# A change to a kernel

A Trainium2 kernel in raw Bass. Each change is traced through the code before it is run; then its result is given, and at the end why.

## The inputs

The reference program's inputs, by name, type and shape:

~~~text
x: float32 [2, 1024, 256]
ctx_1024: float32 [2, 77, 256]
fside_1x16xSxS2_0: float32 [1, 16, 1024, 77]
mask_Bx1x1xS2_ff0: float32 [2, 1, 1, 77]
L0_attn_Wq: float32 [256, 256]
L0_attn_Wk: float32 [256, 256]
L0_attn_Wv: float32 [256, 256]
L0_attn_Wff: float32 [256, 256]
L0_attn_bff: float32 [256]
L0_xattn_Wq: float32 [256, 1024]
L0_xattn_Wk: float32 [256, 1024]
L0_xattn_Wv: float32 [256, 1024]
L0_xattn_Wo: float32 [1024, 256]
L0_xattn_bo: float32 [256]
L0_ffn_ln_g: float32 [256]
L0_ffn_ln_b: float32 [256]
L0_ffn_attn_w: float32 [256, 256]
L0_ffn_attn_b: float32 [256]
L0_ffn_gate_w: float32 [256, 8]
L0_ffn_w1: float32 [8, 256, 1024]
L0_ffn_b1: float32 [8, 1024]
L0_ffn_w2: float32 [8, 1024, 256]
L0_ffn_b2: float32 [8, 256]
L0_ffn_next_w: float32 [256, 256]
L0_ffn_next_b: float32 [256]
L1_attn_adj_rows: int32 [32768]
L1_attn_adj_cols: int32 [32768]
L1_attn_adj_vals: float32 [32768]
L1_attn_wq: float32 [256, 64]
L1_attn_wk: float32 [256, 64]
L1_attn_wv_w: float32 [256, 256]
L1_attn_wv_b: float32 [256]
L1_attn_qkv_w: float32 [256, 1536]
L1_attn_out_w: float32 [512, 256]
L1_attn_out_b: float32 [256]
L1_attn_conv_w: float32 [8, 1, 33, 1]
L1_xattn_Wq: float32 [256, 1024]
L1_xattn_Wk: float32 [256, 1024]
L1_xattn_Wv: float32 [256, 1024]
L1_xattn_Wo: float32 [1024, 256]
L1_ffn_Wg: float32 [8, 256, 256]
L1_ffn_Wu: float32 [8, 256, 256]
L1_ffn_Wd: float32 [8, 256, 256]
L1_ffn_Wr: float32 [256, 8]
L1_ffn_temperature: float32 [1]
~~~

## The kernel

This version passes the check below. Parts that the changes do not touch are left out, as marked.

~~~python
import math
from contextlib import ExitStack
import numpy as np
import concourse.bass as bass
from concourse import mybir
F32 = mybir.dt.float32
F32R = mybir.dt.float32r
BF16 = mybir.dt.bfloat16
I32 = mybir.dt.int32
ALU = mybir.AluOpType
ACT = mybir.ActivationFunctionType
AX = mybir.AxisListType.X
class Signal:
    def __init__(self, sem, raised=0):
        self.sem, self.raised, self.base, self.step = sem, raised, raised, 1
    def up(self):
        self.raised += self.step
        return self.sem, self.step
    def take(self, step):
        self.base, self.step = self.raised, step
# ... lines 21 to 27 left out
    def wait_ge(self, signal, n):
        self.wait_value(signal, signal.base + n * signal.step)
# ... lines 30 to 33 left out
    def step(self, ins, signal=None):
        signal = signal or self.order
        ins.then_inc(*signal.up())
        self.wait_ge(signal, signal.count)
# ... lines 38 to 45 left out
        orders = [self.lasting() for _ in range(5)]
        self.pe, self.dve, self.act, self.pool, self.sp = [
            Engine(e, o) for e, o in zip((nc.tensor, nc.vector, nc.scalar, nc.gpsimd, nc.sync), orders)]
        self.orders = orders
        self.ends, self.stages, self.begin = [], 0, self.lasting()
    def lasting(self, step=1):
        return self.idle.pop(0).take(step)
    def semaphore_for(self, step=1):
# ... lines 54 to 56 left out
    def signals(self, n, step=1):
        return [self.semaphore_for(step) for _ in range(n)]
    def landing(self):
        return self.semaphore_for(16)
# ... lines 61 to 81 left out
    def sb(self, c, name, shape, dt=F32):
        self.places[name] = self.nc.sbuf_base
        return c.enter_context(self.nc.sbuf_tensor(name, shape, dt))
    def over(self, name, first, skip, shape, dt=F32R):
        return self.nc.alloc_sbuf_tensor_at(name, shape, dt, offset=self.places[first] + skip)
def mm(pe, o, l, r, first=True, last=True):
    return pe.e.matmul(o, l, r, start=first, stop=last, skip_group_check=True)
def tt(v, o, a, b, op):
    return v.e.tensor_tensor(o, a, b, op)
def ts(v, o, a, s1, s2, op0, op1):
    if op1 is None:
        return v.e.tensor_scalar(o, a, s1, None, op0)
    return v.e.tensor_scalar(o, a, s1, s2, op0, op1)
def sst(v, o, a, s, b, op0, op1):
    return v.e.scalar_tensor_tensor(out=o, in0=a, scalar=s, in1=b, op0=op0, op1=op1)
# ... lines 97 to 100 left out
def dma(q, o, i):
    return q.e.dma_start(raw(o), raw(i))
# ... lines 103 to 112 left out
        self.K = K
        nc, sb = K.nc, K.sb
# ... lines 115 to 169 left out
        ins = ts(v, self.PL[:, 2:3], self.PL[:, 0:1], 64.0, None, ALU.is_lt, None)
# ... lines 171 to 175 left out
        ins = ts(v, self.PL[:, 2:3], self.PL[:, 2:3], 2.0 ** 100, None, ALU.mult, None)
# ... lines 177 to 194 left out
        ins = ts(v, self.GP[:, 1:2], self.PL[:, 0:1], -log4, 95 * log4, ALU.mult, ALU.add)
# ... lines 196 to 258 left out
    def send(self, g, n=1, lots=4):
        for _ in range(n):
            k = self.sent
            if k < 256 and k // 64 < lots:
                self.sent += 1
                g.wait_ge(self.ready_dve, k // 64 + 1)
                g.wait_ge(self.zero_out, 17)
                if k:
                    g.wait_ge(self.added[(k - 1) % 2], (k - 1) // 2 + 1)
                g.e.indirect_dma_start(self.adj, bass.IndirectOffsetOnAxis(ap=self.IXE[:, k:k + 1], axis=0),
                                       self.EE[:, k:k + 1], None,
                                       compute_op=ALU.add).then_inc(*self.added[k % 2].up())
def transposed(K, pe, src, k, bk, done):
    pe.e.transpose(K.bank(bk)[:, 0:128], src[:, k, 0:128], K.ident[:, :])
    pe.e.transpose(K.bank(bk)[:, 128:256], src[:, k, 128:256], K.ident[:, :]).then_inc(*done.up())
def halves(ap):
    return ap.rearrange("p (c n) -> p c n", c=2)
# ... lines 276 to 287 left out
    SA = K.SA
    for i in range(16):
        before(i)
        ins = v.e.bn_stats(SA[:, i, 0:6], K.X[:, i, :])
    v.step(ins)
    for i in range(16):
        ins = v.e.bn_aggr(SA[:, i, 6:8], SA[:, i, 0:6])
# ... lines 295 to 300 left out
def standard(K, v, i, dst):
    return v.e.tensor_scalar(dst, K.X[:, i, :], K.SA[:, i, 6:7], K.SA[:, i, 8:9], ALU.subtract, ALU.mult)
def stage_a(K, block):
    A, X, XT, ident, bank = K.A, K.X, K.XT, K.ident, K.bank
    pe, v, s, g, sp = K.pe, K.dve, K.act, K.pool, K.sp
    c = ExitStack()
    sb = K.sb
# ... lines 308 to 340 left out
    xt_pe, xt_act, prep_pe, prep_act, prep_dve, prepv_pe, prepv_act = K.signals(7)
    smax_pe, smax_dve, mrow_dve, mrow_pe, mt_act, st_pe, st_act, pv_pe = K.signals(8)
    cx_in, ct_pe, ct_act = K.landing(), K.semaphore_for(), K.semaphore_for()
    ou_act, sel_pe, rb_dve, rq_dve, out_pe, out_dve, var_dve, sd_act, norm_done, xn_pe, xn_act = K.signals(11)
# ... lines 345 to 395 left out
        step = 4
# ... lines 397 to 464 left out
        elif job[0] in ("st", "xt", "prep", "prep_v", "turn", "ctx", "m") or job[0] == "sums":
# ... lines 466 to 479 left out
        free = {}
# ... lines 481 to 484 left out
        for _ in range(16):
# ... lines 486 to 680 left out
        S, parts = ((QS, (0, 1, 0)), (KS, (2, 2, 3)))[part % 2]
# ... lines 682 to 687 left out
        cols = slice(512 * half, 512 * half + 512)
# ... lines 689 to 769 left out
        g.step(g.e.affine_select(out=ident[:, :], in_=ident[:, :], compare_op=ALU.not_equal, fill=1.0, base=0,
                                 pattern=[[-1, 128]], channel_multiplier=1), ident_pool)
# ... lines 772 to 778 left out
        g.step(g.e.affine_select(out=sel[:, :].rearrange("p (a b) -> p a b", a=4),
                                 in_=sel[:, :].rearrange("p (a b) -> p a b", a=4),
                                 compare_op=ALU.not_equal, fill=1.0, base=-16, pattern=[[-32, 4], [0, 32]],
                                 channel_multiplier=1), sel_pool)
# ... lines 783 to 881 left out
    def __init__(self, K, WQ, WK, WV=None, WO=None):
# ... lines 883 to 892 left out
def stage_ctx(K, block, pre, scale, W, gate=None):
    A, X, XT, CT, bank = K.A, K.X, K.XT, K.CT, K.bank
    pe, v, s, g, sp = K.pe, K.dve, K.act, K.pool, K.sp
# ... lines 896 to 898 left out
    def sb(c, name, shape, area=None):
        if first:
            return K.sb(c, name, shape)
        area = area or ROOM
        size = 4 * math.prod(shape[1:])
        area[1] += -(-size // 32) * 32
        return K.over(name, area[0], area[1] - -(-size // 32) * 32, shape, F32)
# ... lines 906 to 933 left out
    kp_pe, kp_copy, vp_pe, vp_act, wt_pe, wt_dve, wt_act, m_pe, m_dve, m_act = K.signals(10)
    u_pe, u_dve, u_act, s_pe, sub_dve, max_dve, exp_act, p_dve, turn_pe, turn_act = K.signals(10)
    wo_pe, y_dve, yb_dve, bm_pool, xt_pe, xt_act, xl_dve, var_dve, sd_act = K.signals(9)
# ... lines 937 to 1036 left out
        free = {}
# ... lines 1038 to 1387 left out
class Shares:
    def __init__(self, K):
        W = K.over("c_WS", "LS", 0, [128, 2, 2, 2, 128])
        self.WS = [[W[:, w, part, :, :] for part in range(2)] for w in range(2)]
        self.W0, self.act, self.dve = K.W0, K.lasting(), K.lasting()
        self.XT = K.XT
# ... lines 1394 to 1406 left out
    def coarse_x(self, s, k, h):
        cols = slice(512 * h, 512 * h + 512)
        s.e.copy(self.XV[0][:, k, cols], self.XT[:, k, cols]).then_inc(*self.x_act.up())
    def fine_x(self, v, k, h):
        cols = slice(512 * h, 512 * h + 512)
        v.wait_ge(self.x_act, 2 * k + h + 1)
        tt(v, self.XV[1][:, k, cols], self.XT[:, k, cols], self.XV[0][:, k, cols].bitcast(F32), ALU.subtract).then_inc(*self.x_dve.up())
def stage_c(K, block):
    A, X, XT, ident, bank = K.A, K.X, K.XT, K.ident, K.bank
    pe, v, s, g, sp = K.pe, K.dve, K.act, K.pool, K.sp
    E = K.edges
    c = ExitStack()
    sb = K.sb
# ... lines 1420 to 1440 left out
    XH = [K.coarse[:, k, :] for k in range(2)]
# ... lines 1442 to 1454 left out
    wo_pe, wo_dve, var_dve, sd_act, norm_done, stat_dve, xt_pe, xt_act = K.signals(8)
    W = 32
# ... lines 1457 to 1584 left out
    ROOTS = (slice(0, 8), *(slice(t, t + 1) for t in range(8, 16)))
    def turn_bank(t):
        return 7 if t < 8 else 6 + t % 2
# ... lines 1588 to 1596 left out
    def tensor(_):
        K.behind(pe)
        free = {}
# ... lines 1600 to 1602 left out
        def product(w, P, bk, src):
# ... lines 1604 to 1609 left out
            parts = [(W, part, k) for k in range(2) for W, part in (
# ... lines 1611 to 1614 left out
        for job in jobs:
            kind, *a = job
            if kind == "prep_k":
                P, half = a
# ... lines 1619 to 1633 left out
            elif kind == "s":
                w, j = a
                P = w // 2
# ... lines 1637 to 1652 left out
            elif kind == "st":
                w, kt = a
                P, t = w // 2, 8 * w + kt
                bk = 2 + 2 * (t % 2)
                cols = slice(kt * 128, kt * 128 + 128)
# ... lines 1658 to 1701 left out
            elif kind in ("prep_v", "prep_w"):
# ... lines 1703 to 1706 left out
                cols = slice(512 * h, 512 * h + 512)
# ... lines 1708 to 1712 left out
                else:
# ... lines 1714 to 1716 left out
                    parts = [(x[:, k, tile], W, k) for k in range(2) for x, W in (
# ... lines 1718 to 1743 left out
    def vector(_):
        K.behind(v)
        for job in jobs:
            kind, *a = job
            if kind == "fine":
                P, w = a
                K.shares.fine(v, P, w)
            elif kind == "split_v":
                h, = a
                cols = slice(512 * h, 512 * h + 512)
                v.wait_ge(wvh_act, h + 1)
                tt(v, WVS[1][:, :, cols], W0.WV[:, :, cols], WVS[0][:, :, cols].bitcast(F32), ALU.subtract).then_inc(*wvl_dve.up())
            elif kind == "prep_k":
                P, half = a
                cols = slice(half * 512, half * 512 + 512)
# ... lines 1759 to 1823 left out
            elif kind == "norm":
# ... lines 1825 to 1828 left out
                v.e.bn_aggr(K.SA[:, t, 6:8], K.SA[:, t, 0:6]).then_inc(*stat_dve.up())
    def scalar(_):
        K.behind(s)
        for job in jobs:
            kind, *a = job
            if kind == "coarse":
                P, w = a
                if P and w:
                    s.wait_ge(k_pe, 2 * P)
                elif P:
                    s.wait_ge(q_pe, 2 * P)
# ... lines 1840 to 1842 left out
            elif kind == "split_v":
                h, = a
                cols = slice(512 * h, 512 * h + 512)
                s.e.copy(WVS[0][:, :, cols], W0.WV[:, :, cols]).then_inc(*wvh_act.up())
            elif kind == "prep_k":
                P, half = a
                cols = slice(half * 512, half * 512 + 512)
                s.wait_ge(k_pe, nth[job])
                if P > 1:
                    s.wait_ge(st_pe, 16 * (P - 1))
                s.e.copy(KH[P % 2][:, cols], bank(prep_bank(P, True))).then_inc(*kh_act.up())
# ... lines 1854 to 1884 left out
            elif kind == "turn_x":
# ... lines 1886 to 1891 left out
                s.e.copy(halves(K.LS[:, kt % 4, :]), halves(bank(x_bank(b, kt))[:, 0:256])).then_inc(*xv_act.up())
# ... lines 1893 to 1898 left out
            elif kind == "root":
                r, = a
                s.wait_ge(var_dve, r + 1)
                s.e.activation(K.SA[:, ROOTS[r], 9], K.SA[:, ROOTS[r], 7], ACT.Sqrt,
                               bias=K.epsc[:, 0:1]).then_inc(*sd_act.up())
            elif kind == "turn":
                t, = a
                s.wait_ge(xt_pe, t + 1)
                s.e.copy(XT[:, :, t * 128:t * 128 + 128], halves(bank(turn_bank(t))[:, 0:256])).then_inc(*xt_act.up())
# ... lines 1908 to 1933 left out
    def sync(_):
        K.behind(sp)
        for job in jobs:
# ... lines 1937 to 1973 left out
            elif kind == "recip":
# ... lines 1975 to 1980 left out
                for h in range(2):
                    dma(sp, RB[w % 2][64 * h:64 * h + 64, :],
                        rdram[64 * h:64 * h + 64, :].rearrange("p k -> (p k)").rearrange("(o n) -> o n", o=1).broadcast_to(
# ... lines 1984 to 1986 left out
def row(K, name, n=256):
    return K.A[name].rearrange("(o d) -> o d", o=1).broadcast_to([128, n])
class Consts:
    def __init__(self, K):
        self.CR = K.over("f_CR", "LS", 0, [84, 128], F32)
        self.AW = K.over("f_AW", "LS", 512, [128, 2, 256], F32)
        self.cr_in, self.aw_in = K.lasting(16), K.lasting(16)
    def load(self, sp, A):
        for place, name in ((slice(0, 64), "L0_ffn_b1"), (slice(64, 80), "L0_ffn_b2")):
            dma(sp, self.CR[place, :], A[name].rearrange("e (f p) -> (e f) p", p=128)).then_inc(*self.cr_in.up())
        for place, name in ((slice(80, 82), "L0_ffn_ln_g"), (slice(82, 84), "L0_ffn_ln_b")):
            dma(sp, self.CR[place, :], A[name].rearrange("(f p) -> f p", p=128)).then_inc(*self.cr_in.up())
        dma(sp, self.AW[:, :, :], A["L0_ffn_attn_w"].rearrange("(c p) n -> p c n", p=128)).then_inc(*self.aw_in.up())
def stage_f(K, block):
    A, X, XT, bank = K.A, K.X, K.XT, K.bank
# ... lines 2002 to 2055 stand in the diff
                yield "wt", w, j
        for n in range(12, 16):
            yield "xt", n
        for j in range(2):
# ... lines 2060 to 2133 stand in the diff
            elif kind == "wt":
# ... lines 2135 to 2143 stand in the diff
                        ins = pe.e.transpose(bank(K.ahead.wt_bank(w, j))[:, 256 * q + 128 * k:256 * q + 128 * k + 128],
                                             K.ahead.WA[:, k, 512 * w + 128 * p:512 * w + 128 * p + 128], K.ident[:, :])
                ins.then_inc(*wt_pe.up())
    def vector(_):
        K.behind(v)
# ... lines 2149 to 2155 stand in the diff
        v.step(v.e.reciprocal(SA[:, :, 8], SA[:, :, 9]))
# ... lines 2157 to 2163 stand in the diff
            if kind == "a":
                t, = a
# ... lines 2166 to 2188 stand in the diff
                if r:
# ... lines 2190 to 2221 stand in the diff
        v.wait_ge(wt_pe, 2)
        v.e.tensor_copy(*K.ahead.turned(1, 0)).then_inc(*K.ahead.wt_dve.up())
        v.wait_ge(xt_act, 16)
        for m in range(2):
            ins = landmarks(m, 6, 8)
        ins.then_inc(*xl_dve.up())
        v.wait_ge(wt_pe, 4)
        v.e.tensor_copy(*K.ahead.turned(1, 1)).then_inc(*K.ahead.wt_dve.up())
    def landmarks(m, first, last):
        a, b = 8 * m + first, 8 * m + last
        return v.e.tensor_reduce(K.ahead.XL[:, :, 8 * a:8 * b],
                                 XT[:, :, 128 * a:128 * b].rearrange("p c (m l) -> p c m l", l=16), AX, ALU.add)
    def scalar(_):
        K.behind(s)
        s.e.activation(SA[:, :, 9], SA[:, :, 7], ACT.Sqrt, bias=K.epsc[:, 0:1]).then_inc(*sd_act.up())
        s.wait_ge(cc_dve, 1)
        for job in jobs:
            kind, *a = job
            if kind == "turn":
# ... lines 2241 to 2265 stand in the diff
                s.wait_ge(var_dve, r + 1)
                s.e.activation(by_half[:, :, es, 9], by_half[:, :, es, 7], ACT.Sqrt, bias=K.epsc[:, 0:1]).then_inc(*root_act.up())
            elif kind == "xt":
                n, = a
                i = tiles[n]
                s.wait_ge(xt_pe, n + 1)
                s.e.copy(XT[:, :, i * 128:i * 128 + 128], halves(bank(xt_bank(n))[:, 0:256])).then_inc(*xt_act.up())
            elif kind == "wt_copy":
                w, j = a
                s.wait_ge(wt_pe, 2 * j + w + 1)
# ... lines 2276 to 2292 stand in the diff
            if e == 3:
                K.ahead.load(sp, A, ahead_in)
    K.run(block, tensor, vector, scalar, gpsimd, sync)
    c.close()
class Ahead:
    def __init__(self, K, c, WO):
        sb = K.sb
# ... lines 2300 to 2303 left out
        self.TT = sb(c, "d_TT", [128, 8, 160])
        self.VBB = sb(c, "d_VBB", [128, 256])
        self.OBB = sb(c, "d_OBB", [128, 256])
        self.XL = sb(c, "d_XL", [128, 2, 128])
        self.WT = [WO[:, 4 * w:4 * w + 4, :] for w in range(2)]
# ... lines 2309 to 2315 stand in the diff
    def load(self, sp, A, landed):
        for name, W in (("L1_attn_qkv_w", self.WA[:, :, :]), ("L1_attn_wv_w", self.WVW[:, :, :]),
                        ("L1_attn_out_w", self.WOUT[:, :, :]), ("L1_attn_wq", self.WQK[:, :, 0:64]),
                        ("L1_attn_wk", self.WQK[:, :, 64:128])):
            dma(sp, W, A[name].rearrange("(c p) n -> p c n", p=128)).then_inc(*landed.up())
        dma(sp, self.TT[:, :, :], A["conv_toeplitz"]).then_inc(*landed.up())
        dma(sp, self.VBB[:, :], row(self.K, "L1_attn_wv_b")).then_inc(*landed.up())
        dma(sp, self.OBB[:, :], row(self.K, "L1_attn_out_b")).then_inc(*landed.up())
def stage_d(K, block, W1, tiles):
    A, X, XT, bank = K.A, K.X, K.XT, K.bank
    pe, v, s, g, sp = K.pe, K.dve, K.act, K.pool, K.sp
    adj = K.edges.adj
    H = K.ahead
# ... lines 2329 to 2331 left out
    sb = K.sb
    VV = sb(c, "d_VV", [128, 8, 512])
    EN = sb(c, "d_EN", [128, 16, 256])
# ... lines 2335 to 2343 left out
    M = {n: sb(c2, "d_" + n, [128, 4, 64]) for n in ("AT", "z", "zT", "xzT", "t", "I4", "W3", "W2")}
# ... lines 2345 to 2353 left out
    WQ, WK, WV, WO = tiles
# ... lines 2355 to 2358 left out
    WT, wt_act, wt_dve = H.WT, H.wt_act, H.wt_dve
# ... lines 2360 to 2362 left out
    a2_pe, a2s_dve, a2e_act, a2_dve, col_pe, rm_dve, rmt_pe, inv_dve, sc_pe, sc_dve, at_pe, at_dve, z0_dve = K.signals(13)
# ... lines 2364 to 2367 left out
    o_pe, o_act, o_dve, e_pe, eb_dve, en_dve, en_pool, et_pe, et_act = K.signals(9)
# ... lines 2369 to 2394 left out
    def schedule():
# ... lines 2396 to 2432 left out
        for half in range(2):
            for p in range(4):
                yield "o", half, p
# ... lines 2436 to 2454 left out
        elif job[0] in ("e", "et", "qk", "adj"):
            place[job] = {"e": 0, "et": 2, "qk": 4, "adj": 6}[job[0]] + job[1] % 2
    def low(i):
        return bank(i)[:, 0:256].rearrange("p (a n) -> p a n", n=64)
    def high(i):
# ... lines 2460 to 2466 stand in the diff
        def product(o, left, right, done):
            for p in range(4):
                for h in range(2):
                    rows = slice(64 * h, 64 * h + 64)
                    ins = mm(pe, o[rows, p, :], left[rows, p, :], right[rows, p, :])
            ins.then_inc(*done.up())
        for job in jobs:
# ... lines 2474 to 2484 left out
            elif kind == "a2":
                pe.wait_ge(l_act, 2)
                for bp in range(8):
                    b, p = divmod(bp, 4)
                    for h in range(2):
                        rows = slice(64 * h, 64 * h + 64)
# ... lines 2491 to 2493 left out
            elif kind == "v":
                i, = a
                for k in range(2):
                    ins = mm(pe, bank(bk), XT[:, k, 128 * i:128 * i + 128], WA[:, k, 1024:1536], k == 0, k == 1)
                ins.then_inc(*v_pe.up())
                free[bk] = [(v_act, i + 1)]
            elif kind == "m":
                w, k = a
                pe.wait_ge(wt_dve if w else wt_act, 2)
# ... lines 2503 to 2515 left out
            elif kind == "rm":
# ... lines 2517 to 2519 left out
                pe.e.transpose(bank(2)[0:1, 128:256], RM[:, 1:2], K.ident[:, :]).then_inc(*rmt_pe.up())
# ... lines 2521 to 2617 left out
            elif kind == "o":
                half, p = a
# ... lines 2620 to 2633 left out
                ins.then_inc(*o_pe.up())
# ... lines 2635 to 2674 left out
    def vector(_):
# ... lines 2676 to 2682 left out
        for job in jobs:
# ... lines 2684 to 2780 left out
                v.e.tensor_copy(M["W2"][:, :, :], low(2)).then_inc(*w2_dve.up())
            elif kind == "o":
                half, p = a
# ... lines 2784 to 2817 left out
    def scalar(_):
        K.behind(s)
        for job in jobs:
# ... lines 2821 to 2867 left out
            elif kind == "o":
                half, p = a
# ... lines 2870 to 2914 left out
class Gate:
    def __init__(self, K, EN, VB, al):
        self.K, self.EN, self.VB, self.al, self.SG = K, EN, VB, al, K.LS
        self.NM = K.stt[:, 0, 0:4]
    def signals(self):
        K = self.K
        self.sig_act, self.sq_act, self.dif_dve, self.mul_dve, self.mul_pool, self.mix_dve, self.mix_stat = K.signals(7)
        self.sd_act, self.rs_dve, self.x_act, self.x_dve, self.xt_pe, self.xt_act = K.signals(6)
    def mixed(self, engine, i):
        engine.wait_ge(self.mul_pool if i % 2 else self.mul_dve, i // 2 + 1)
    def vector(self, n):
        v, EN, X, SA, al = self.K.dve, self.EN, self.K.X, self.K.SA, self.al
# ... lines 2927 to 2945 left out
    ROOTS = (slice(0, 4), slice(4, 16))
    def roots_dve(self, r):
        v, SA = self.K.dve, self.K.SA
        tiles = self.ROOTS[r]
# ... lines 2950 to 2964 left out
    def roots_act(self, r):
        s, SA = self.K.act, self.K.SA
        tiles = self.ROOTS[r]
# ... lines 2968 to 2970 left out
        s, X = self.K.act, self.K.X
# ... lines 2972 to 2991 left out
class Experts:
    def __init__(self, K, tiles):
        WQ, WK, WV, WO = [t[:, :, :].rearrange("p a n -> p (a n)") for t in tiles]
# ... lines 2995 to 3014 left out
def stage_h(K, block, out):
    A, X, XT, SA, bank = K.A, K.X, K.XT, K.SA, K.bank
    pe, v, s, g, sp = K.pe, K.dve, K.act, K.pool, K.sp
    Q = K.experts
    c = ExitStack()
    sb = K.sb
    WH = sb(c, "h_WH", [128, 8, 3, 2, 256], F32R)
    WL = sb(c, "h_WL", [128, 8, 3, 2, 256], F32R)
    XH = [sb(c, f"h_XH{i}", [128, 2, 512], F32R) for i in range(2)]
    XLo = [sb(c, f"h_XL{i}", [128, 2, 512], F32R) for i in range(2)]
    HH = [sb(c, f"h_HH{i}", [128, 2, 512], F32R) for i in range(2)]
    HL = [sb(c, f"h_HL{i}", [128, 2, 512], F32R) for i in range(2)]
# ... lines 3027 to 3035 left out
    up_pe, silu_act, pr_dve, hh_act, hl_dve, down_pe, acc_dve = K.signals(7)
    var_dve, sd_act, nm_dve, x_dve, x_act = K.signals(5)
# ... lines 3038 to 3074 left out
    def tensor(_):
        K.behind(pe)
        for job in jobs:
# ... lines 3078 to 3080 left out
            elif kind == "up":
                n, = a
                tb, e = divmod(n, 8)
                for i in range(2):
                    for w in range(2):
# ... lines 3086 to 3090 left out
                        parts = [(W, x, k) for k in range(2) for W, x in ((WH, XH), (WL, XH), (WH, XLo))]
# ... lines 3092 to 3094 left out
            elif kind == "down":
# ... lines 3096 to 3099 left out
                for i in range(4):
# ... lines 3101 to 3104 left out
                    parts = [(h, W, k) for k in range(2) for h, W in ((HH, WH), (HH, WL), (HL, WH))]
# ... lines 3106 to 3254 left out
        g.step(g.e.affine_select(out=LT[:, :, :], in_=LT[:, :, :], compare_op=ALU.is_ge, fill=1.0, base=0, pattern=[[-1, 8], [1, 8]],
                          channel_multiplier=0), lt_pool)
# ... lines 3257 to 3270 left out
def build(nc, A, out):
    with ExitStack() as ctx:
        K = Kernel(nc, ctx, A)
        PS = ctx.enter_context(nc.psum_tensor("PS", [128, 4096], F32))
        K.bank = lambda i, n=1: PS[:, 512 * i:512 * (i + n)]
        K.X = K.sb(ctx, "X", [128, 16, 256])
        K.XT = K.sb(ctx, "XT", [128, 2, 2048])
        K.ident = K.sb(ctx, "ident", [128, 128])
        K.epsc = K.sb(ctx, "epsc", [128, 1])
        K.onesf = K.sb(ctx, "onesf", [128, 128])
        K.ZB = K.sb(ctx, "ZB", [128, 256])
        K.stt = K.sb(ctx, "stt", [128, 4, 16])
        K.LS = K.sb(ctx, "LS", [128, 4, 256])
        K.SA = K.sb(ctx, "SA", [128, 16, 10])
        K.CT = K.sb(ctx, "CT", [128, 2, 154])
        K.EE = K.sb(ctx, "e_EE", [128, 256])
        K.IXE = K.sb(ctx, "e_IX", [128, 256], I32)
        parts = ExitStack()
        K.HL = [K.sb(parts, f"a_{n}", [128, 1024], F32R) for n in ("QH", "QL", "KH", "KL")]
        QH, QL, KH, KL = [t[:, :].bitcast(F32) for t in K.HL]
        K.W0 = Weights(K, (QH, QL), (KH, KL))
        ectx = ExitStack()
        K.edges = Edges(K, ectx)
        with nc.Block() as block:
# ... lines 3295 to 3309 left out
            WQ, WK, WV = [K.sb(last, "g_" + n, [128, 2, 1024]) for n in ("WQ", "WK", "WV")]
            WO = K.sb(last, "g_WO", [128, 8, 256])
# ... lines 3312 to 3324 left out
def kernel(**inputs):
# ... lines 3326 to 3329 left out
    for name in inputs:
        if name in _UNUSED:
            continue
        if name == "L1_attn_conv_w":
# ... lines 3334 to 3339 left out
            A["conv_toeplitz"] = nc.dram_tensor("in_conv", a.shape, F32, kind="ExternalInput").ap()
# ... lines 3341 to 3354 left out
~~~

## The check

Each version is built for the chip and then run in the instruction-level simulator with its race detector on. The run must end, and the outputs must be finite and agree with the reference within bounds. A version can fail by a data race, a semaphore race, a deadlock, NaN or inf, wrong values, a read of memory that it has not written, or a refusal by the build. The simulator fills memory that was never written with NaN and refuses most reads of bytes that still belong to an earlier tile.

## Change 1, to the kernel above

~~~diff
--- before.py
+++ after.py
@@ -2002,54 +2002,78 @@
     pe, v, s, g, sp = K.pe, K.dve, K.act, K.pool, K.sp
     c = ExitStack()
     sb = K.sb
-    GT = sb(c, "f_GT", [128, 2, 2048])
-    NW = sb(c, "f_NW", [128, 2, 256])
+    GH = [sb(c, f"f_GH{i}", [128, 2, 2, 128], F32R) for i in range(3)]
+    GL = [sb(c, f"f_GL{i}", [128, 2, 2, 128], F32R) for i in range(3)]
     AB = sb(c, "f_AB", [128, 256])
     NBB = sb(c, "f_NB", [128, 256])
     W1 = [sb(c, f"f_W1{i}", [128, 2, 1024]) for i in range(2)]
     W2 = [sb(c, f"f_W2{i}", [128, 8, 256]) for i in range(2)]
-    HT = [sb(c, f"f_HT{i}", [128, 8, 256]) for i in range(2)]
-    YT = [sb(c, f"f_YT{i}", [128, 2, 256]) for i in range(2)]
+    W1L = [K.over(f"f_W1L{i}", f"f_W1{i}", 0, [128, 2, 1024]) for i in range(2)]
+    W2L = [K.over(f"f_W2L{i}", f"f_W2{i}", 0, [128, 8, 256]) for i in range(2)]
+    W1H = [K.over(f"f_W1H{i}", "a_QH", 8192 * i, [128, 2, 1024]) for i in range(2)]
+    W2H = [K.over(f"f_W2H{i}", "a_QH", 16384 + 8192 * i, [128, 8, 256]) for i in range(2)]
+    NW = sb(c, "f_NW", [128, 2, 256])
+    NWL = K.over("f_NWL", "f_NW", 0, [128, 2, 256])
+    NWH = sb(c, "f_NWH", [128, 2, 256], F32R)
+    HT = [sb(c, f"f_HT{i}", [128, 2, 256]) for i in range(4)]
+    HTL = [K.over(f"f_HTL{i}", f"f_HT{i}", 0, [128, 2, 256]) for i in range(4)]
+    HTH = [sb(c, f"f_HTH{i}", [128, 2, 256], F32R) for i in range(4)]
+    YTH = [sb(c, f"f_YTH{i}", [128, 2, 256], F32R) for i in range(2)]
+    YTL = [sb(c, f"f_YTL{i}", [128, 2, 256], F32R) for i in range(2)]
     TN = sb(c, "f_TN", [128, 4, 256])
     TM = sb(c, "f_TM", [128, 4, 256])
+    FM = sb(c, "f_FM", [128, 4, 256])
     CC = sb(c, "f_CC", [128, 84])
     CR, AW = K.consts.CR, K.consts.AW
     cr_in, aw_in = K.consts.cr_in, K.consts.aw_in
-    rows_in, nw_in, ahead_in = [K.landing() for _ in range(3)]
+    rows_in, next_in, nw_in, ahead_in = [K.landing() for _ in range(4)]
     w1_in = [K.landing() for _ in range(2)]
     w2_in = [K.landing() for _ in range(2)]
     cc_pe, cc_dve, sd_act, n_dve, nt_pe, nt_act = K.signals(6)
-    a_pe, a_dve, at_dve, gt_pe, gt_act = K.signals(5)
-    h_pe, h_act, y_pe, y_dve, o_pe, o_dve, gelu_act, sum_dve = K.signals(8)
+    a_pe, a_dve, at_dve, gt_pe, gt_act, gl_dve = K.signals(6)
+    w1h_act, w1l_dve, w2h_act, w2l_dve, nwh_act, nwl_dve = K.signals(6)
+    h_pe, h_act, hh_act, hl_dve, y_pe, yh_act, yl_dve, o_pe, o_dve, gelu_act, sum_dve = K.signals(11)
     var_dve, root_act, x_dve, xt_pe, xt_act, xl_dve, wt_pe = K.signals(7)
-    gt_pair = [GT[:, k, :].rearrange("p (m t) -> p m t", m=2) for k in range(2)]
     SA = K.SA
     by_half = SA[:, :, :].rearrange("p (m e) n -> p m e n", m=2)
+    x_pair = X[:, :, :].rearrange("p (m e) d -> p m e d", m=2)
     tiles = [e + 8 * m for e in range(8) for m in range(2)]
     LATE = (slice(0, 6), slice(6, 8))
     def schedule():
-        for i in range(20):
-            if i < 16:
-                yield "turn", i
-            if 2 <= i < 18:
-                yield "a", i - 2
-            if i >= 4:
-                yield "turn_g", i - 4
-        for e in range(8):
-            n = 0
-            for f in range(8):
-                yield "h", e, f
-                if e == 7:
-                    yield "xt", f
-            for d in range(2):
-                yield "y", e, d
-                if e == 7:
-                    yield "xt", 8 + 2 * d
-                    yield "xt", 9 + 2 * d
-            if e == 6:
+        for kind, i in (("turn", 0), ("turn", 1), ("turn", 2), ("a", 0), ("turn", 3), ("a", 1), ("turn_g", 0), ("a", 2),
+                        ("turn_g", 1), ("a", 3), ("turn_g", 2), ("turn_g", 3)):
+            yield kind, i
+            if kind == "turn_g" and i in (1, 3):
+                yield "split1", 0, i // 2
+        for P in range(34):
+            e, p = divmod(P, 4)
+            if P == 1:
+                yield "split_n",
+            if P < 32:
+                yield "h", P
+                if e < 6:
+                    i = 2 * e + 4
+                    for kind, n in ((("turn", i),), (("a", i), ("turn", i + 1)), (("turn_g", i), ("a", i + 1)),
+                                    (("turn_g", i + 1),))[p]:
+                        yield kind, n
+                if p < 2:
+                    yield "split2", e, p
+                elif e < 7:
+                    yield "split1", e + 1, p - 2
+            if P == 32:
+                yield "marks", 0
+            if P >= 2:
+                yield "y", P - 2
+            if P == 33:
+                yield "marks", 1
+            if p == 2 and e:
+                yield "o", e - 1
+            if P == 26:
                 yield "root", 0
-            for m in range(2):
-                yield "o", e, m
+            if 29 <= P < 33:
+                for n in range(3):
+                    yield "xt", 3 * (P - 29) + n
+        yield "o", 7
         yield "root", 1
         for j in range(2):
             for w in range(2):
@@ -2060,74 +2084,98 @@
             yield "wt_copy", 0, j
     jobs = list(schedule())
     def xt_bank(n):
-        return 7 if n < 12 else (7, 0, 1, 2)[n - 12]
+        return (0, 1, 2, 6)[n - 12] if n > 11 else 5 + n % 2
+    def turn_bank(i):
+        return 5 if i > 3 else (0, 1, 2, 7)[i]
+    def a_bank(i):
+        return 6 if i > 3 else (4, 5, 6, 3)[i]
+    def back_bank(i):
+        return 5 if i > 3 else (0, 1, 4, 7)[i]
+    def cols(i):
+        return slice(128 * tiles[i], 128 * tiles[i] + 128)
+    def gated(G, i):
+        return G[i // 2 % 3][:, :, i % 2, :]
     def tensor(_):
         K.behind(pe)
         pe.wait_ge(cr_in, 4)
-        pe.e.transpose(bank(0)[:, 0:84], CR[:, :], K.ident[0:84, 0:84]).then_inc(*cc_pe.up())
+        pe.e.transpose(bank(5)[:, 0:84], CR[:, :], K.ident[0:84, 0:84]).then_inc(*cc_pe.up())
         for job in jobs:
             kind, *a = job
             if kind == "turn":
                 i, = a
                 pe.wait_ge(n_dve, i + 1)
-                if i > 1:
-                    pe.wait_ge(nt_act, 2 * (i - 1))
-                transposed(K, pe, TN, i % 4, 2 + i % 2, nt_pe)
+                if i > 4 and i % 2:
+                    pe.wait_ge(nt_act, 2 * i)
+                elif i > 4:
+                    pe.wait_ge(gl_dve, i)
+                transposed(K, pe, TN, i % 4, turn_bank(i), nt_pe)
             elif kind == "a":
                 t, = a
-                bk = 4 + t % 2
                 pe.wait_ge(nt_act, 2 * (t + 1))
                 pe.wait_ge(aw_in, 1)
-                if t > 1:
-                    pe.wait_ge(a_dve, t - 1)
-                mm(pe, bank(bk)[:, 0:256], XT[:, 0, 128 * t:128 * t + 128], AW[:, 0, :], True, False)
-                mm(pe, bank(bk)[:, 0:256], XT[:, 1, 128 * t:128 * t + 128], AW[:, 1, :], False, True).then_inc(*a_pe.up())
+                if t > 4:
+                    pe.wait_ge(a_dve, t)
+                o = bank(a_bank(t))[:, 0:256]
+                mm(pe, o, XT[:, 0, cols(t)], AW[:, 0, :], True, False)
+                mm(pe, o, XT[:, 1, cols(t)], AW[:, 1, :], False, True).then_inc(*a_pe.up())
             elif kind == "turn_g":
                 t, = a
                 pe.wait_ge(at_dve, t + 1)
-                if t > 1:
-                    pe.wait_ge(gt_act, t - 1)
-                transposed(K, pe, TM, t % 4, 6 + t % 2, gt_pe)
+                if t > 3 and t % 2:
+                    pe.wait_ge(gl_dve, t)
+                elif t > 3:
+                    pe.wait_ge(nt_act, 2 * (t + 2))
+                transposed(K, pe, FM, t % 4, back_bank(t), gt_pe)
             elif kind == "h":
-                e, f = a
-                bk = f % 3
-                n = 8 * e + f
-                pe.wait_ge(w1_in[e % 2], e // 2 + 1)
-                pe.wait_ge(gt_act, 16)
+                P, = a
+                e, p = divmod(P, 4)
+                pe.wait_ge(w1l_dve, 2 * e + p // 2 + 1)
+                pe.wait_ge(gl_dve, 2 * e + 2)
                 pe.wait_ge(cc_dve, 1)
-                if f > 2:
-                    pe.wait_ge(h_act, n - 2)
-                elif e:
-                    pe.wait_ge(h_act, 8 * (e - 1) + (6 + f if f < 2 else 5) + 1)
-                for k in range(2):
-                    ins = mm(pe, bank(bk)[:, 0:256].rearrange("p (m t) -> p m t", m=2), W1[e % 2][:, k, 128 * f:128 * f + 128],
-                             gt_pair[k][:, :, 128 * e:128 * e + 128], k == 0, k == 1)
-                ins.then_inc(*h_pe.up())
+                for f in (2 * p, 2 * p + 1):
+                    n = 8 * e + f
+                    if n > 2:
+                        pe.wait_ge(h_act, n - 2)
+                    parts = [(W, G, k) for k in range(2) for W, G in ((W1H, GH), (W1L, GH), (W1H, GL))]
+                    for q, (W, G, k) in enumerate(parts):
+                        ins = mm(pe, bank(n % 3)[:, 0:256], W[e % 2][:, k, 128 * f:128 * f + 128],
+                                 G[e % 3][:, k, :, :].rearrange("p m t -> p (m t)"), q == 0, q == 5)
+                    ins.then_inc(*h_pe.up())
             elif kind == "y":
-                e, d = a
-                pe.wait_ge(w2_in[e % 2], e // 2 + 1)
-                if e:
-                    pe.wait_ge(y_dve, 2 * e - 1 + d)
-                for f in range(8):
-                    pe.wait_ge(h_act, 8 * e + f + 1)
-                    ins = mm(pe, bank(3 + d)[:, 0:256], W2[e % 2][:, f, 128 * d:128 * d + 128], HT[e % 2][:, f, :], f == 0, f == 7)
+                P, = a
+                e, p = divmod(P, 4)
+                pe.wait_ge(w2l_dve, 2 * e + p // 2 + 1)
+                pe.wait_ge(hl_dve, P + 1)
+                if e > 1:
+                    pe.wait_ge(yl_dve, 2 * (e - 1))
+                for d in range(2):
+                    parts = [(W, h, j) for j in range(2) for W, h in ((W2H, HTH), (W2L, HTH), (W2H, HTL))]
+                    for q, (W, h, j) in enumerate(parts):
+                        ins = mm(pe, bank(3 + e % 2)[:, 256 * d:256 * d + 256], W[e % 2][:, 2 * p + j, 128 * d:128 * d + 128],
+                                 h[P % 4][:, j, :], p == 0 and q == 0, p == 3 and q == 5)
                 ins.then_inc(*y_pe.up())
             elif kind == "o":
-                e, m = a
-                pe.wait_ge(y_dve, 2 * (e + 1))
-                pe.wait_ge(nw_in, 1)
+                e, = a
+                pe.wait_ge(yl_dve, 2 * (e + 1))
+                pe.wait_ge(nwl_dve, 1)
                 if e:
-                    pe.wait_ge(o_dve, 2 * e - 1 + m)
-                for k in range(2):
-                    ins = mm(pe, bank(5 + m)[:, 0:256], YT[e % 2][:, k, 128 * m:128 * m + 128], NW[:, k, :], k == 0, k == 1)
+                    pe.wait_ge(o_dve, e)
+                for m in range(2):
+                    parts = [(y, N, k) for k in range(2) for y, N in ((YTH, NWH), (YTH, NWL), (YTL, NWH))]
+                    for q, (y, N, k) in enumerate(parts):
+                        ins = mm(pe, bank(7)[:, 256 * m:256 * m + 256], y[e % 2][:, k, 128 * m:128 * m + 128], N[:, k, :],
+                                 q == 0, q == 5)
                 ins.then_inc(*o_pe.up())
             elif kind == "xt":
                 n, = a
                 pe.wait_ge(x_dve, n + 1)
-                if n < 13:
-                    pe.wait_ge(gt_act, 16)
-                    if n:
-                        pe.wait_ge(xt_act, n)
+                if 1 < n < 12:
+                    pe.wait_ge(xt_act, n - 1)
+                elif n < 2:
+                    pe.wait_ge(gl_dve, 16)
+                    pe.wait_ge(a_dve, 16)
+                elif n == 15:
+                    pe.wait_ge(xt_act, 12)
                 else:
                     pe.wait_ge(h_act, 64)
                 transposed(K, pe, X, tiles[n], xt_bank(n), xt_pe)
@@ -2135,9 +2183,10 @@
                 w, j = a
                 pe.wait_ge(ahead_in, 8)
                 if j:
-                    pe.wait_ge(o_dve, 15 + w)
+                    pe.wait_ge(xt_act, 12)
+                    pe.wait_ge(o_dve, 8)
                 else:
-                    pe.wait_ge(y_dve, 15 + w)
+                    pe.wait_ge(yl_dve, 16)
                 for q in range(2):
                     for k in range(2):
                         p = 2 * j + q
@@ -2149,7 +2198,7 @@
         def norm(i):
             if i > 3:
                 v.wait_ge(nt_pe, i - 3)
-            standard(K, v, i, TN[:, i % 4, :]).then_inc(*n_dve.up())
+            standard(K, v, tiles[i], TN[:, i % 4, :]).then_inc(*n_dve.up())
         def normed(n):
             standard(K, v, tiles[n], X[:, tiles[n], :]).then_inc(*x_dve.up())
         v.wait_ge(sd_act, 1)
@@ -2157,7 +2206,7 @@
         for i in range(3):
             norm(i)
         v.wait_ge(cc_pe, 1)
-        v.e.tensor_copy(CC[:, :], bank(0)[:, 0:84]).then_inc(*cc_dve.up())
+        v.e.tensor_copy(CC[:, :], bank(5)[:, 0:84]).then_inc(*cc_dve.up())
         norm(3)
         for job in jobs:
             kind, *a = job
@@ -2166,23 +2215,52 @@
                 v.wait_ge(a_pe, t + 1)
                 if t > 3:
                     v.wait_ge(gt_pe, t - 3)
-                tt(v, TM[:, t % 4, :], bank(4 + t % 2)[:, 0:256], X[:, t, :], ALU.add).then_inc(*a_dve.up())
-                v.wait_ge(a_dve, t + 1)
-                v.wait_ge(rows_in, 2)
-                tt(v, TM[:, t % 4, :], TM[:, t % 4, :], AB[:, :], ALU.add).then_inc(*at_dve.up())
+                tt(v, FM[:, t % 4, :], bank(a_bank(t))[:, 0:256], X[:, tiles[t], :], ALU.add).then_inc(*a_dve.up())
                 if t + 4 < 16:
                     norm(t + 4)
+                v.wait_ge(a_dve, t + 1)
+                v.wait_ge(rows_in, 1)
+                tt(v, FM[:, t % 4, :], FM[:, t % 4, :], AB[:, :], ALU.add).then_inc(*at_dve.up())
+            elif kind == "turn_g":
+                t, = a
+                v.wait_ge(gt_act, t + 1)
+                tt(v, gated(GL, t), halves(bank(back_bank(t))[:, 0:256]), gated(GH, t).bitcast(F32),
+                   ALU.subtract).then_inc(*gl_dve.up())
+            elif kind == "split1":
+                e, i = a
+                half = slice(512 * i, 512 * i + 512)
+                v.wait_ge(w1h_act, 2 * e + i + 1)
+                tt(v, W1L[e % 2][:, :, half], W1[e % 2][:, :, half], W1H[e % 2][:, :, half].bitcast(F32),
+                   ALU.subtract).then_inc(*w1l_dve.up())
+            elif kind == "split2":
+                e, i = a
+                fs = slice(4 * i, 4 * i + 4)
+                v.wait_ge(w2h_act, 2 * e + i + 1)
+                tt(v, W2L[e % 2][:, fs, :], W2[e % 2][:, fs, :], W2H[e % 2][:, fs, :].bitcast(F32),
+                   ALU.subtract).then_inc(*w2l_dve.up())
+            elif kind == "split_n":
+                v.wait_ge(nwh_act, 1)
+                tt(v, NWL[:, :, :], NW[:, :, :], NWH[:, :, :].bitcast(F32), ALU.subtract).then_inc(*nwl_dve.up())
+            elif kind == "h":
+                P, = a
+                v.wait_ge(hh_act, P + 1)
+                tt(v, HTL[P % 4][:, :, :], HT[P % 4][:, :, :], HTH[P % 4][:, :, :].bitcast(F32),
+                   ALU.subtract).then_inc(*hl_dve.up())
             elif kind == "y":
-                e, d = a
-                v.wait_ge(y_pe, 2 * e + d + 1)
-                if e > 1:
-                    v.wait_ge(o_pe, 2 * (e - 1))
-                ts(v, YT[e % 2][:, d, :], bank(3 + d)[:, 0:256], CC[:, 64 + 2 * e + d:65 + 2 * e + d], None, ALU.add,
-                   None).then_inc(*y_dve.up())
-                if e == 7 and d == 0:
-                    for m in range(2):
-                        v.wait_ge(xt_act, 10)
-                        landmarks(m, 0, 5)
+                P, = a
+                e, p = divmod(P, 4)
+                if p == 3:
+                    if e > 1:
+                        v.wait_ge(o_pe, e - 1)
+                    for d in range(2):
+                        by, bias = bank(3 + e % 2)[:, 256 * d:256 * d + 256], CC[:, 64 + 2 * e + d:65 + 2 * e + d]
+                        v.wait_ge(yh_act, 2 * e + d + 1)
+                        sst(v, YTL[e % 2][:, d, :], by, bias, YTH[e % 2][:, d, :].bitcast(F32), ALU.add,
+                            ALU.subtract).then_inc(*yl_dve.up())
+            elif kind == "marks":
+                m, = a
+                v.wait_ge(xt_act, 10)
+                landmarks(m, 0, 5)
             elif kind == "root":
                 r, = a
                 es = LATE[r]
@@ -2190,32 +2268,31 @@
                     v.step(v.e.bn_aggr(SA[:, 15, 6:8], SA[:, 15, 0:6]), var_dve)
                 v.wait_ge(root_act, r + 1)
                 v.step(v.e.reciprocal(by_half[:, :, es, 8], by_half[:, :, es, 9]))
-                for n in range(12 if r else 0, 16 if r else 6):
+                for n in range(12 if r else 0, 16 if r else 3):
                     normed(n)
-            elif kind == "h":
-                e, f = a
-                if e == 7 and f < 6:
-                    normed(6 + f)
+            elif kind == "xt":
+                n, = a
+                if n < 9:
+                    normed(3 + n)
             elif kind == "o":
-                e, m = a
-                i = e + 8 * m
-                n = 2 * e + m
-                tm = TM[:, i % 4, :]
-                v.wait_ge(o_pe, n + 1)
-                v.wait_ge(gt_pe, 16)
-                if m:
-                    v.wait_ge(sum_dve, n)
-                elif e > 3:
-                    v.wait_ge(sum_dve, 2 * (e - 3))
-                tt(v, tm, bank(5 + m)[:, 0:256], NBB[:, :], ALU.add).then_inc(*o_dve.up())
-                v.wait_ge(gelu_act, n + 1)
-                tt(v, X[:, i, :], X[:, i, :], tm, ALU.add).then_inc(*sum_dve.up())
-                v.wait_ge(sum_dve, n + 1)
-                v.step(v.e.bn_stats(SA[:, i, 0:6], X[:, i, :]))
-                if n < 15:
-                    ins = v.e.bn_aggr(SA[:, i, 6:8], SA[:, i, 0:6])
-                    if n == 11:
-                        ins.then_inc(*var_dve.up())
+                e, = a
+                pair = TM[:, 2 * (e % 2):2 * (e % 2) + 2, :]
+                v.wait_ge(o_pe, e + 1)
+                if e > 1:
+                    v.wait_ge(sum_dve, e - 1)
+                v.wait_ge(next_in, 1)
+                tt(v, pair, halves(bank(7)), NBB[:, :].unsqueeze(1).broadcast_to([128, 2, 256]), ALU.add).then_inc(*o_dve.up())
+                v.wait_ge(gelu_act, e + 1)
+                tt(v, x_pair[:, :, e, :], x_pair[:, :, e, :], pair, ALU.add).then_inc(*sum_dve.up())
+                v.wait_ge(sum_dve, e + 1)
+                for i in (e, e + 8):
+                    ins = v.e.bn_stats(SA[:, i, 0:6], X[:, i, :])
+                v.step(ins)
+                for i in (e, e + 8):
+                    if i < 15:
+                        ins = v.e.bn_aggr(SA[:, i, 6:8], SA[:, i, 0:6])
+                if e == 5:
+                    ins.then_inc(*var_dve.up())
         v.wait_ge(xt_act, 12)
         for m in range(2):
             landmarks(m, 5, 6)
@@ -2241,25 +2318,52 @@
                 i, = a
                 s.wait_ge(nt_pe, i + 1)
                 for k in range(2):
-                    s.e.activation(XT[:, k, i * 128:i * 128 + 128], bank(2 + i % 2)[:, 128 * k:128 * k + 128], ACT.Identity,
+                    s.e.activation(XT[:, k, cols(i)], bank(turn_bank(i))[:, 128 * k:128 * k + 128], ACT.Identity,
                                    bias=CC[:, 82 + k:83 + k], scale=CC[:, 80 + k:81 + k]).then_inc(*nt_act.up())
             elif kind == "turn_g":
                 t, = a
                 s.wait_ge(gt_pe, t + 1)
-                s.e.copy(GT[:, :, t * 128:t * 128 + 128], halves(bank(6 + t % 2)[:, 0:256])).then_inc(*gt_act.up())
+                s.e.copy(gated(GH, t), halves(bank(back_bank(t))[:, 0:256])).then_inc(*gt_act.up())
+            elif kind == "split1":
+                e, i = a
+                half = slice(512 * i, 512 * i + 512)
+                s.wait_ge(w1_in[e % 2], e // 2 + 1)
+                s.e.copy(W1H[e % 2][:, :, half], W1[e % 2][:, :, half]).then_inc(*w1h_act.up())
+            elif kind == "split2":
+                e, i = a
+                fs = slice(4 * i, 4 * i + 4)
+                s.wait_ge(w2_in[e % 2], e // 2 + 1)
+                s.e.copy(W2H[e % 2][:, fs, :], W2[e % 2][:, fs, :]).then_inc(*w2h_act.up())
+            elif kind == "split_n":
+                s.wait_ge(nw_in, 1)
+                s.e.copy(NWH[:, :, :], NW[:, :, :]).then_inc(*nwh_act.up())
             elif kind == "h":
-                e, f = a
-                n = 8 * e + f
-                s.wait_ge(h_pe, n + 1)
-                if e > 1:
-                    s.wait_ge(y_pe, 2 * (e - 1))
-                s.e.activation(HT[e % 2][:, f, :], bank(f % 3)[:, 0:256], ACT.Gelu,
-                               bias=CC[:, 8 * e + f:8 * e + f + 1]).then_inc(*h_act.up())
+                P, = a
+                e, p = divmod(P, 4)
+                for j in range(2):
+                    n = 2 * P + j
+                    s.wait_ge(h_pe, n + 1)
+                    if P > 3:
+                        s.wait_ge(y_pe, P - 3)
+                    s.e.activation(HT[P % 4][:, j, :], bank(n % 3)[:, 0:256], ACT.Gelu,
+                                   bias=CC[:, n:n + 1]).then_inc(*h_act.up())
+                s.wait_ge(h_act, 2 * P + 2)
+                s.e.copy(HTH[P % 4][:, :, :], HT[P % 4][:, :, :]).then_inc(*hh_act.up())
+            elif kind == "y":
+                P, = a
+                e, p = divmod(P, 4)
+                if p == 3:
+                    s.wait_ge(y_pe, P + 1)
+                    if e > 1:
+                        s.wait_ge(o_pe, e - 1)
+                    for d in range(2):
+                        s.e.activation(YTH[e % 2][:, d, :], bank(3 + e % 2)[:, 256 * d:256 * d + 256], ACT.Identity,
+                                       bias=CC[:, 64 + 2 * e + d:65 + 2 * e + d]).then_inc(*yh_act.up())
             elif kind == "o":
-                e, m = a
-                i = e + 8 * m
-                s.wait_ge(o_dve, 2 * e + m + 1)
-                s.e.activation(TM[:, i % 4, :], TM[:, i % 4, :], ACT.Gelu).then_inc(*gelu_act.up())
+                e, = a
+                pair = TM[:, 2 * (e % 2):2 * (e % 2) + 2, :]
+                s.wait_ge(o_dve, e + 1)
+                s.e.activation(pair, pair, ACT.Gelu).then_inc(*gelu_act.up())
             elif kind == "root":
                 r, = a
                 es = LATE[r]
@@ -2276,17 +2380,21 @@
                 s.e.copy(*K.ahead.turned(w, j)).then_inc(*K.ahead.wt_act.up())
     def gpsimd(_):
         K.behind(g)
-        K.edges.send(g, 40)
+        K.edges.send(g, 34)
     def sync(_):
         K.behind(sp)
         def load(name, W, landed):
             dma(sp, W, A[name].rearrange("(c p) n -> p c n", p=128)).then_inc(*landed.up())
-        dma(sp, AB[:, :], row(K, "L0_ffn_attn_b")).then_inc(*rows_in.up())
-        dma(sp, NBB[:, :], row(K, "L0_ffn_next_b")).then_inc(*rows_in.up())
         for e in range(8):
             if e > 1:
-                sp.wait_ge(y_pe, 2 * (e - 1))
+                sp.wait_ge(h_pe, 8 * (e - 1))
+            if e == 0:
+                dma(sp, AB[:, :], row(K, "L0_ffn_attn_b")).then_inc(*rows_in.up())
+            elif e == 1:
+                dma(sp, NBB[:, :], row(K, "L0_ffn_next_b")).then_inc(*next_in.up())
             dma(sp, W1[e % 2][:, :, :], A["L0_ffn_w1"][e].rearrange("(c p) n -> p c n", p=128)).then_inc(*w1_in[e % 2].up())
+            if e > 1:
+                sp.wait_ge(y_pe, 4 * (e - 1))
             dma(sp, W2[e % 2][:, :, :], A["L0_ffn_w2"][e].rearrange("(c p) n -> p c n", p=128)).then_inc(*w2_in[e % 2].up())
             if e == 1:
                 load("L0_ffn_next_w", NW[:, :, :], nw_in)
@@ -2309,7 +2417,7 @@
         self.wt_act, self.wt_dve = K.lasting(), K.lasting()
         self.K = K
     def wt_bank(self, w, j):
-        return 3 + 2 * j + w
+        return (3, 5, 4, 7)[2 * w + j]
     def turned(self, w, j):
         return (self.WT[w][:, 2 * j:2 * j + 2, :],
                 self.K.bank(self.wt_bank(w, j)).rearrange("p (q n) -> p q n", q=2))
@@ -2460,7 +2568,7 @@
         return bank(i)[:, 256:512].rearrange("p (a n) -> p a n", n=64)
     def tensor(_):
         K.behind(pe)
-        free = {4: [(wt_dve, 1)], 5: [(wt_act, 2)], 6: [(wt_dve, 2)]}
+        free = {4: [(wt_dve, 1)], 5: [(wt_act, 2)], 7: [(wt_dve, 2)]}
         def bank_free(bk):
             for signal, n in free.get(bk, ()):
                 pe.wait_ge(signal, n)
~~~

### Trace

1. Hunks in order.
   - Tiles: `f_GT`, the old `f_HT` and `f_YT` go. `GH/GL` (rings of 3), `W1H/W2H` over `a_QH`, in-place `W1L/W2L/NWL/HTL`, `NWH`, a ring of 4 `HT/HTH`, `YTH/YTL` and `FM` come.
   - Signals: new `gl_dve`, `w1h_act` … `nwl_dve`, `hh_act`, `hl_dve`, `yh_act`, `yl_dve`, `next_in`.
   - Schedule: turns are interleaved with the 34 steps P; new kinds `split1`, `split2`, `split_n`, `marks`.
   - Banks: turn 0,1,2,7 then 5; a 4,5,6,3 then 6; back 0,1,4,7 then 5; h n%3; y 3+e%2 with both d in one bank; o in 7 with both m; xt in 5/6, then 0,1,2,6; cc in 5.
   - Matmuls: each product of h, y and o becomes three float32r products.
   - DVE, ACT, SP: splits, residues, paired gelu, reordered loads with new waits.
   - `wt_bank` becomes (3,5,4,7); stage_d's `free` names bank 7 instead of 6.

2. Space. Out: 16 (GT) + 16 (HT) + 4 (YT) = 36 KiB per partition. In: 12 (GH, GL) + 2 (NWH) + 16 (HT, HTH) + 8 (YTH, YTL) + 4 (FM) = 42 KiB. Growth is 6 KiB and the total cannot be formed. `W1H/W2H` cover 32 KiB from `a_QH`; the four printed `a_` tiles give 16 KiB, and what follows them is in left-out lines.

3. First turns and banks. Does a(1) overwrite bank 5 before CC is copied? a(1) waits `nt_act` 4, and ACT starts its turns only after `s.wait_ge(cc_dve, 1)`; closed. turn_g 0 in bank 0 waits `at_dve` 1, which follows a(0), which waited `nt_act` 2; turn 0 is read out. turn_g 2 in bank 4: `at_dve` 3 implies a(0) was read. turn_g 3 in bank 7: a(3) waited `nt_act` 8.

4. a(4) goes to bank 6 after a(2), yet the wait is only `if t > 4`. Is a(2) read out? PE passed h(0) first, whose `gl_dve` 2 comes on DVE after a(2), and DVE itself waited `a_dve` 3 before a(2)'s second add. Closed. turn 4 in bank 5 follows h(0) likewise, so a(1) has been read.

5. Bank 5 in steady state: turn 4, turn 5, g4, g5, turn 6. turn 5 waits `nt_act` 10; g4 waits `nt_act` 12; g5 waits `gl_dve` 5; turn 6 waits `gl_dve` 6, and each `gl_dve` follows `gt_act`. Both readers of each occupant are covered.

6. Gate ring: pair 3 (t=6,7) reuses slot 0, read by h(0..3). turn_g 6 is issued on PE at P=6. The Trainium skill says matmuls start and complete in program order, so `gt_pe` 7 follows those reads, and ACT's copy waits for it.

7. Weights. W1 for e=2 waits `h_pe` 8, the number reached when e=0 has finished. W2 for e=2 waits `y_pe` 4, that is y(3), issued at P=5, before split2 of e=2 at P=8. At e=7 the values are 48 and 24; the same distances hold. No cycle appears. HT slot P%4 waits `y_pe` P-3, which covers y(P-4).

8. h banks: n=3 returns to bank 0 with `h_act` 1, and n=63 waits 61; right distance. n=0 and n=1 need g0 and g1 read out, covered by `gl_dve` 2.

9. y, P=0 (e=0, p=0), bank 3. d=0 writes columns 0:256 with six matmuls, the first with start because `p == 0 and q == 0`. Then d=1 writes columns 256:512 of the same bank, and its first matmul also has start. Does the second start harm the still open d=0 group? The Trainium skill's PSUM page says that a `first_mm` matmul clears the written bits over the whole 2 KiB bank for the quadrants written, while the data stays. Both outputs cover all 128 partitions and 256 fp32 columns; two of those make exactly one bank. So after d=1's start, columns 0:256 hold the d=0 sum with clear bits.

10. P=1 (p=1): d=0 issues `start` False for q=0. The bits of columns 0:256 are clear, so that product overwrites; q=1..5 add. The p=0 contribution, hidden blocks f=0 and f=1, is lost. p=2 and p=3 add normally, since no further start falls in this bank. d=1 started last and keeps all four parts.

11. Could something else rescue it? The p=0 parts of both d are issued in one job, with nothing between them that reseeds. `skip_group_check=True` in `mm` suggests that no group check guards it. Every e from 0 to 7 takes the same path, e=7 from P=28 in bank 4. The result is finite: DVE and ACT read columns 0:256 with blocks f=2..7 only, plus the bias, so half of YT is missing a quarter of its 1024-term sum.

12. o in bank 7: m=0 finishes all six matmuls before m=1 starts, so clearing its bits loses nothing. `halves(bank(7))` gives [128,2,256], which matches `pair`. `o_dve` e holds the next o until the bank is read. y's reuse waits `yl_dve` 2(e-1), and `yl_dve` follows `yh_act`, so both readers are done.

13. Residue at y: `sst` takes one PSUM tensor and one SBUF tensor; that respects the limit of one PSUM tensor input. `split_n` writes NWL before o(0) through `nwl_dve` 1.

14. marks 0 waits `xt_act` 10, and xt 9 is issued at P=32 on PE after y(30), which needs `hl_dve` 31 and `w2l_dve` 16, both already raised. normed(9) comes at DVE's xt 6, at P=31. `var_dve` rises at o(5), P=26, before root 0. xt 12–14 wait `h_act` 64, xt 15 waits `xt_act` 12. wt banks 3 and 4 wait `yl_dve` 16, bank 5 waits `xt_act` 12, bank 7 waits `o_dve` 8. No hang or conflict found.

15. Weighing: the printed waits close races and cycles. The lost first quarter in the d=0 half of every expert's second layer is certain on every schedule, finite, and raises no error. It feeds the gelu, the residual and all later stages, so disagreement with the reference is far above rounding. The forecast is wrong values.

Verdict before the run: it gives wrong values (chance of passing: 4 in 100).

### Result

The version failed with a data race.

~~~text
PsumBankConflict: PSUM bank conflict (core 0): DVE READ(PS) and the earlier Activation READ(PS) both use PSUM bank 3, partitions 0-31, and nothing orders them: the earlier instruction is Activation instruction #1328 and engine DVE is only synchronized with Activation instructions through #1327.
Prior Instruction I-19728 : ACT Activation out=[dt.float32r@f_YTH0_set+256:[[512, 128], [1, 256]]] in=[dt.float32@PS_set+1792:[[4096, 128], [1, 256]], dt.float32@f_CC_set+65:[[84, 128], [1, 1]], 1, 0] func=ActivationFunctionType.Identity  update:S[s111]++1
Current Instruction I-19310 : DVE TensorScalarPtr wait:S[s111]>=4 out=[dt.float32r@f_YTL0_set:[[512, 128], [1, 256]]] in=[dt.float32@PS_set+1536:[[4096, 128], [1, 256]], dt.float32@f_CC_set+64:[[84, 128], [1, 1]], dt.float32@f_YTH0_set:[[512, 128], [1, 256]]] op0=AluOpType.add reverse0=False op1=AluOpType.subtract reverse1=False apply_transpose=False is_tensor_scalar_addr=False is_scalar_tensor_tensor=True is_tensor_tensor_scan=False negate_second_output=False  update:S[s112]++1
~~~

## Trying a fix

The message names two unordered reads of bank 3. ACT #1328 reads `PS` 1792 = 3·512 + 256 with `CC` column 65, so it is the `YTH` activation for e=0, d=1. The DVE reads 1536 = 3·512 with column 64: the residue for d=0. Its `v.wait_ge(yh_act, 2 * e + d + 1)` asks for one rise, reached at #1327, while the second activation may still read the bank's other half. Disjoint columns do not help. A repair can hold both residues until both activations end, count 2e+2; ACT waits for no residue between them, so that cannot block. Steps 9 to 11 found a separate slip on the same shared bank: the d=1 start clears the open d=0 group's bits. Only d=0 may start there.

~~~diff
--- before.py
+++ after.py
@@ -2153,5 +2153,5 @@
                     for q, (W, h, j) in enumerate(parts):
                         ins = mm(pe, bank(3 + e % 2)[:, 256 * d:256 * d + 256], W[e % 2][:, 2 * p + j, 128 * d:128 * d + 128],
-                                 h[P % 4][:, j, :], p == 0 and q == 0, p == 3 and q == 5)
+                                 h[P % 4][:, j, :], p == 0 and d == 0 and q == 0, p == 3 and q == 5)
                 ins.then_inc(*y_pe.up())
             elif kind == "o":
@@ -2255,5 +2255,5 @@
                     for d in range(2):
                         by, bias = bank(3 + e % 2)[:, 256 * d:256 * d + 256], CC[:, 64 + 2 * e + d:65 + 2 * e + d]
-                        v.wait_ge(yh_act, 2 * e + d + 1)
+                        v.wait_ge(yh_act, 2 * e + 2)
                         sst(v, YTL[e % 2][:, d, :], by, bias, YTH[e % 2][:, d, :].bitcast(F32), ALU.add,
                             ALU.subtract).then_inc(*yl_dve.up())
~~~

Both ACT reads of the bank now precede either DVE read, for every expert. The d=0 start clears the whole bank, so d=1's first product finds clear bits and overwrites, and later products add in both halves. No space or count changes. The remaining risk is a fault hidden behind this one: the area after `a_QH`, the reordered tail, or banks 6 and 7 entering `stage_d`, whose waits are partly left out. Chance of passing: 77 in 100.

The patched version passed the check.

The run confirms that waiting for both activations removes the reported conflict, and nothing else shows behind it; the patched version was not run on a chip. The patch cures the race and gives up only an overlap that the shared bank forbids. The start hunk was not run alone, so its need rests on the bit rule. "No space or count changes" is loose: the d=0 wait rises from 2e+1 to 2e+2.

## Why change 1 failed

The rule that decides the case is in the Trainium skill's PSUM page: two engines may not access one PSUM bank in the same 32-partition quadrant at once, even when both only read and their columns are disjoint. Before the change each d had its own bank, `bank(3 + d)`, and only DVE read it.

The second rule is on the same page: a start clears the written bits of the whole bank in the quadrants written, so one start serves two groups there.

A chip could be harmed: the page measured ScalarE-read against VectorE-read raising `PSUM_COLLISION`, with wrong data. The amount of overlap here was not run.

The trace in hindsight. Step 12 is where the fault was missed: "`yl_dve` follows `yh_act`, so both readers are done." It tested reuse of the bank by PE and never set the two readers against each other. What it says of that reuse is true, but it does not order DVE's d=0 read against ACT's d=1 read. Writing out the awaited count for e=0, d=0 gives 1, while ACT still has d=1 to read in the same bank. Step 13 then checked the operand legality of `sst` and the order of `split_n`. Step 15's "the printed waits close races and cycles" is false of races for the same reason; step 14's "No hang or conflict found" holds for the tail that it checked, and does not reach this pair.

Steps 9 to 11 are not refuted. The loss that they trace was not run to an output, since the race stopped the failing run first. The patched version lacks that fault, because only d=0 starts in the bank. Step 15 forecast wrong values, although a conflict between instructions is met before outputs are compared.

To carry over. When a change packs two outputs into one PSUM bank and more than one engine accesses them, check each wait by bank and 32-partition quadrant, not by columns: any two accesses from different engines to the same bank and quadrant must be ordered, reads against reads included. Check too whether a second start lands in that bank and quadrant while another group there still has products to add.
